# Pool value-split staging through a new scratch buffer, and the placement of TensorE waits ahead of the output transposes

A Trainium2 kernel in raw Bass, reviewed for correctness before it was run.

## The reference

~~~python
import numpy as np
import jax
import jax.numpy as jnp
def _softmax(x, axis=-1):
    return jax.nn.softmax(x, axis=axis)
def _gelu(x):
    return jax.nn.gelu(x, approximate=True)
def _silu(x):
    return jax.nn.silu(x)
def _sigmoid(x):
    return jax.nn.sigmoid(x)
def _layernorm(x, axis=-1, eps=1e-05):
    m = jnp.mean(x, axis=axis, keepdims=True)
    v = jnp.var(x, axis=axis, keepdims=True)
    return (x - m) / jnp.sqrt(v + eps)
def _scatter_add(tgt, idx, src, axis=0):
    return tgt.at[idx].add(src)
def _segment_sum(src, seg, n):
    return jax.ops.segment_sum(src, seg, n)
kernel_name = 'mk_seq_postln_d1_jaxref_r8_f0b7d1'
def setup_inputs(seed: int=0):
    np.random.seed(seed)
    _w = jnp.asarray
    def _L0_attn_setup():
        import jax, jax.numpy as jnp
        import numpy as np
        def _sin_rpe(Lq, d_model, dtype):
            inv_freq = 1.0 / 10000.0 ** (jnp.arange(0, d_model, 2, dtype=jnp.float32) / d_model)
            pos = jnp.arange(-(Lq - 1), Lq, dtype=jnp.float32)
            ang = pos[:, None] * inv_freq[None, :]
            emb = jnp.zeros((2 * Lq - 1, d_model), dtype=jnp.float32)
            emb = emb.at[:, 0::2].set(jnp.sin(ang)).at[:, 1::2].set(jnp.cos(ang))
            return emb.astype(dtype)
        def _rel_shift(x):
            B, H, Lq, Lr = x.shape
            xp = jnp.concatenate([jnp.zeros((B, H, Lq, 1), x.dtype), x], axis=-1)
            xp = xp.reshape(B, H, Lr + 1, Lq)
            return xp[:, :, 1:].reshape(B, H, Lq, Lr)[..., Lr - Lq:]
        key = jax.random.key(seed)
        ks = jax.random.split(key, 7)
        B, Lq, D, H = (1, 256, 128, 16)
        d_head = D // H
        s = 0.02
        return {'w': jax.random.normal(ks[0], (B, Lq, D), jnp.float32), 'Wq': jax.random.normal(ks[1], (D, D), jnp.float32) * s, 'Wk': jax.random.normal(ks[2], (D, D), jnp.float32) * s, 'Wv': jax.random.normal(ks[3], (D, D), jnp.float32) * s, 'Wr': jax.random.normal(ks[4], (D, D), jnp.float32) * s, 'u_bias': jax.random.normal(ks[5], (H, d_head), jnp.float32) * 0.02, 'v_bias': jax.random.normal(ks[6], (H, d_head), jnp.float32) * 0.02}
    _L0_attn_in = _L0_attn_setup()
    def _L0_ffn_setup():
        import jax, jax.numpy as jnp
        import numpy as np
        key = jax.random.key(seed)
        ks = jax.random.split(key, 7)
        B, N, D, F, E = (4, 256, 128, 512, 8)
        s_in = 1.0 / np.sqrt(D)
        s_ff = 1.0 / np.sqrt(F)
        return {'x': jax.random.normal(ks[0], (B, N, D), dtype=jnp.float32), 'Wg': jax.random.normal(ks[1], (D, E), dtype=jnp.float32) * s_in, 'bg': jnp.zeros((E,), dtype=jnp.float32), 'W1': jax.random.normal(ks[2], (E, D, F), dtype=jnp.float32) * s_in, 'b1': jnp.zeros((E, F), dtype=jnp.float32), 'W2': jax.random.normal(ks[3], (E, F, D), dtype=jnp.float32) * s_ff, 'b2': jnp.zeros((E, D), dtype=jnp.float32)}
    _L0_ffn_in = _L0_ffn_setup()
    _d = {'L0_attn_w': _L0_attn_in['w'], 'L0_attn_Wq': _L0_attn_in['Wq'], 'L0_attn_Wk': _L0_attn_in['Wk'], 'L0_attn_Wv': _L0_attn_in['Wv'], 'L0_attn_Wr': _L0_attn_in['Wr'], 'L0_attn_u_bias': _L0_attn_in['u_bias'], 'L0_attn_v_bias': _L0_attn_in['v_bias'], 'L0_ffn_Wg': _L0_ffn_in['Wg'], 'L0_ffn_bg': _L0_ffn_in['bg'], 'L0_ffn_W1': _L0_ffn_in['W1'], 'L0_ffn_b1': _L0_ffn_in['b1'], 'L0_ffn_W2': _L0_ffn_in['W2'], 'L0_ffn_b2': _L0_ffn_in['b2']}
    _x0 = _d['L0_attn_w']
    _d['L0_attn_w'] = jax.random.normal(jax.random.fold_in(jax.random.key(seed), 1), (16, 256, 128), dtype=_x0.dtype)
    del _x0
    return _d
def reference(L0_attn_w, L0_attn_Wq, L0_attn_Wk, L0_attn_Wv, L0_attn_Wr, L0_attn_u_bias, L0_attn_v_bias, L0_ffn_Wg, L0_ffn_bg, L0_ffn_W1, L0_ffn_b1, L0_ffn_W2, L0_ffn_b2):
    def _L0_attn_ref(w, Wq, Wk, Wv, Wr, u_bias, v_bias):
        import jax, jax.numpy as jnp
        import numpy as np
        def _sin_rpe(Lq, d_model, dtype):
            inv_freq = 1.0 / 10000.0 ** (jnp.arange(0, d_model, 2, dtype=jnp.float32) / d_model)
            pos = jnp.arange(-(Lq - 1), Lq, dtype=jnp.float32)
            ang = pos[:, None] * inv_freq[None, :]
            emb = jnp.zeros((2 * Lq - 1, d_model), dtype=jnp.float32)
            emb = emb.at[:, 0::2].set(jnp.sin(ang)).at[:, 1::2].set(jnp.cos(ang))
            return emb.astype(dtype)
        def _rel_shift(x):
            B, H, Lq, Lr = x.shape
            xp = jnp.concatenate([jnp.zeros((B, H, Lq, 1), x.dtype), x], axis=-1)
            xp = xp.reshape(B, H, Lr + 1, Lq)
            return xp[:, :, 1:].reshape(B, H, Lq, Lr)[..., Lr - Lq:]
        B, Lq, D = w.shape
        H, d_head = u_bias.shape
        scale = 1.0 / np.sqrt(d_head).astype(np.float32)
        r = _sin_rpe(Lq, D, w.dtype)
        q = (w @ Wq.T).reshape(B, Lq, H, d_head).transpose(0, 2, 1, 3)
        k = (w @ Wk.T).reshape(B, Lq, H, d_head).transpose(0, 2, 1, 3)
        v = (w @ Wv.T).reshape(B, Lq, H, d_head).transpose(0, 2, 1, 3)
        rp = (r @ Wr.T).reshape(2 * Lq - 1, H, d_head).transpose(1, 0, 2)
        AC = jnp.einsum('bhid,bhjd->bhij', q + u_bias[None, :, None, :], k)
        BD = jnp.einsum('bhid,hjd->bhij', q + v_bias[None, :, None, :], rp)
        BD = _rel_shift(BD)
        attn = jax.nn.softmax((AC + BD) * scale, axis=-1)
        out = jnp.einsum('bhij,bhjd->bhid', attn, v)
        return out.transpose(0, 2, 1, 3).reshape(B, Lq, D)
    def _L0_ffn_ref(x, Wg, bg, W1, b1, W2, b2):
        import jax, jax.numpy as jnp
        import numpy as np
        TOP_K = 2
        gate_scores = jax.nn.softmax(x @ Wg + bg, axis=-1)
        topk_scores, topk_idx = jax.lax.top_k(gate_scores, TOP_K)
        h = jax.nn.relu(jnp.einsum('bnd,edf->ebnf', x, W1) + b1[:, None, None, :])
        eo = jnp.einsum('ebnf,efd->ebnd', h, W2) + b2[:, None, None, :]
        eo_bne = jnp.transpose(eo, (1, 2, 0, 3))
        gathered = jnp.take_along_axis(eo_bne, topk_idx[..., None], axis=2)
        output = jnp.sum(topk_scores[..., None] * gathered, axis=2)
        return output
    x = L0_attn_w
    x = _layernorm(x + _L0_attn_ref(x, L0_attn_Wq, L0_attn_Wk, L0_attn_Wv, L0_attn_Wr, L0_attn_u_bias, L0_attn_v_bias), axis=-1)
    x = _layernorm(x + _L0_ffn_ref(x, L0_ffn_Wg, L0_ffn_bg, L0_ffn_W1, L0_ffn_b1, L0_ffn_W2, L0_ffn_b2), axis=-1)
    return x
_drawn_inputs = setup_inputs
def setup_inputs(seed=0):
    import zlib
    import numpy as np
    out = dict(_drawn_inputs(seed))
    spreads = {'L0_ffn_bg': (0.0, 0.1), 'L0_ffn_b1': (0.0, 0.275), 'L0_ffn_b2': (0.0, 0.1)}
    factors = {'L0_attn_Wq': 8.0,
     'L0_attn_Wk': 8.0,
     'L0_attn_Wr': 8.0,
     'L0_attn_u_bias': 8.0,
     'L0_attn_v_bias': 24.028}
    for name, (base, spread) in spreads.items():
        noise = np.random.default_rng([zlib.crc32(name.encode()), seed]).standard_normal(out[name].shape)
        drawn = base * np.exp(spread * noise) if base else spread * noise
        out[name] = jnp.asarray(drawn.astype(out[name].dtype))
    for name, factor in factors.items():
        out[name] = (out[name] * factor).astype(out[name].dtype)
    return out
~~~

## The kernel before

This version passed the check below.

Parts that the change does not touch are left out, as marked.

~~~python
from contextlib import ExitStack
import numpy as np
import concourse.bass as bass
from concourse import mybir
F32 = mybir.dt.float32
F32R = mybir.dt.float32r
ALU = mybir.AluOpType
ACT = mybir.ActivationFunctionType
AX = mybir.AxisListType
P = 128
B, L, D = 16, 256, 128
H = 16
DH = D // H
E, F = 8, 512
FC = F // P
TOK = B * L
SCALE = 1.0 / float(np.sqrt(np.float32(DH)))
EPS = 1e-5
NHI = 8
HALF = 2
LO = 16
SHIFT = HALF * LO
NREL = L + SHIFT
REL_PAD = 2 * L
GB = 2
NG = B // GB
STEP_TILES = 4
UNIT_STEPS = LO // STEP_TILES
PAIR = 2
PAIRS = H // PAIR
PAIR_UNITS = PAIR * HALF
PAIR_STEPS = PAIR_UNITS * UNIT_STEPS
STEPS = PAIRS * PAIR_STEPS
VG = 4
VQ = B // VG
VE = DH + 1
VW = 32
PV_LAG = UNIT_STEPS + 1
OUT_LAG = 2 * UNIT_STEPS + 1
TAIL = PV_LAG + 1
TILES = TOK // P
CHUNK = 512
CHUNKS = TOK // CHUNK
CT = CHUNK // P
HN = E * FC
def attention_moe_kernel(nc, w_tok, wT, WqT, WkT, WvT, WrT, u_bias, v_bias, sin_low, sin_up, ident_in, earlier_in,
                         sel_in, Wg, bg, W1, b1T, W2, b2, out):
    with ExitStack() as whole:
        def sem(name):
            return whole.enter_context(nc.semaphore(name))
        def alloc(stack, name, shape, dt=F32):
            return stack.enter_context(nc.sbuf_tensor(name, shape, dt))
        def psum(stack, name, shape):
            return stack.enter_context(nc.psum_tensor(name, shape, F32))
        q_rel_dram = nc.dram_tensor("q_rel_dram", [D, HALF, NHI, 2, 2, B * LO], F32).ap()
        q_key_dram = nc.dram_tensor("q_key_dram", [D, HALF, B, 2 * P], F32).ap()
        key_dram = nc.dram_tensor("key_dram", [D, B, 2 * L], F32).ap()
        rel_dram = nc.dram_tensor("rel_dram", [NHI, D, 2, 2, NREL], F32).ap()
        attn = alloc(whole, "attn", [P, TILES, D])
        x_sb = alloc(whole, "x_sb", [P, TILES, D])
        ident = alloc(whole, "ident", [P, P])
        att = ExitStack()
        v_all = alloc(att, "v_all", [P, TILES, H, DH + 1])
        q_rel = alloc(att, "q_rel", [P, HALF, 2, NHI, B, LO], F32R)
        q_key = alloc(att, "q_key", [P, HALF, 2, NHI, B, LO], F32R)
# ... lines 66 to 83 left out
        C_LOADS = 9
        STORES = 6
        with ExitStack() as st:
# ... lines 87 to 149 left out
                sp.wait_ge(rel_stored, 16 * NHI)
            @block.tensor
            def _(pe):
                pe.wait_ge(c_loaded, 16 * C_LOADS)
                for c in range(NG):
                    slot = c % 2
                    if c % 2 == 0:
                        pe.wait_ge(wt_loaded[c // 2], 16)
                    cols = wT_sb[:, c * CHUNK:(c + 1) * CHUNK]
                    if c >= 2:
                        pe.wait_ge(q_full, c - 1)
                    nc.tensor.matmul(q_ps[:, slot, :], wq_sb[:], cols, start=True, stop=True).then_inc(q_done, 1)
                    if c >= 2:
                        pe.wait_ge(k_full, c - 1)
                    nc.tensor.matmul(k_ps[:, slot, :], wk_sb[:], cols, start=True, stop=True).then_inc(k_done, 1)
                    if c >= 2:
                        pe.wait_ge(v_copied, c - 1)
                    for t in range(CT):
                        last = nc.tensor.matmul(v_ps[:, slot, t, :], cols[:, t * P:(t + 1) * P], wv_sb[:],
                                                start=True, stop=True)
                    last.then_inc(v_done, 1)
                    if c == 0:
                        for up in range(2):
                            last = nc.tensor.matmul(rel_ps[:, up, :], wr_sb[:], sins[:, up, :], start=True, stop=True)
                        last.then_inc(rel_done, 1)
            @block.scalar
            def _(act):
                act.wait_ge(biases_scaled, 1)
                for c in range(NG):
                    slot = c % 2
                    if c >= 2:
                        act.wait_ge(low_done, c - 1)
                        act.wait_ge(stored[slot], 16 * STORES * (c // 2))
                    act.wait_ge(q_done, c + 1)
                    src = q_ps[:, slot, :].rearrange("p (b i) -> p b i", b=GB)
                    nc.scalar.activation(full_u[:, slot], src, ACT.Identity, bias=bias[:, 2:3], scale=SCALE)
                    nc.scalar.activation(full_v[:, slot, :, 0:L], src, ACT.Identity,
                                         bias=bias[:, 3:4], scale=SCALE).then_inc(q_full, 1)
                    act.wait_ge(k_done, c + 1)
                    nc.scalar.copy(full_k[:, slot], k_ps[:, slot, :].rearrange("p (b i) -> p b i", b=GB)).then_inc(
                        k_full, 1)
                    act.wait_ge(q_full, c + 1)
                    act.wait_ge(k_full, c + 1)
                    for up in range(2):
                        for half in range(HALF):
                            nc.scalar.copy(stage_rel[:, slot, up, 0, half], rel_view(slot, up, half))
                    for half in range(HALF):
                        nc.scalar.copy(stage_q[:, slot, half, :, 0, :].rearrange("p b (h l) -> p b h l", h=NHI),
                                       key_view(slot, half))
                    nc.scalar.copy(stage_k[:, slot, :, 0, :], full_k[:, slot]).then_inc(high_done, 1)
                    if c == 0:
                        act.wait_ge(rel_done, 1)
                        nc.scalar.copy(rel_stage[:, :, 0, :], rel_ps[:]).then_inc(rel_high, 1)
            @block.vector
            def _(dve):
                nc.vector.memset(full_v[:, :, :, L:L + SHIFT], 0.0)
                nc.vector.memset(v_all[:, :, :, DH:DH + 1], 1.0)
                dve.wait_ge(c_loaded, 16 * C_LOADS)
                nc.vector.tensor_scalar(bias[:, 2:4], bias[:, 0:2], SCALE, None, ALU.mult).then_inc(biases_scaled, 1)
                for c in range(NG):
                    slot = c % 2
                    dve.wait_ge(v_done, c + 1)
                    nc.vector.tensor_copy(v_all[:, CT * c:CT * (c + 1), :, 0:DH],
                                          v_ps[:, slot].rearrange("p t (h d) -> p t h d", h=H)).then_inc(v_copied, 1)
                    dve.wait_ge(high_done, c + 1)
                    for up in range(2):
                        for half in range(HALF):
                            nc.vector.tensor_tensor(stage_rel[:, slot, up, 1, half], rel_view(slot, up, half),
                                                    stage_rel[:, slot, up, 0, half].bitcast(F32), ALU.subtract)
                    for half in range(HALF):
                        low = stage_q[:, slot, half, :, 1, :].rearrange("p b (h l) -> p b h l", h=NHI)
                        high = stage_q[:, slot, half, :, 0, :].bitcast(F32).rearrange("p b (h l) -> p b h l", h=NHI)
                        nc.vector.tensor_tensor(low, key_view(slot, half), high, ALU.subtract)
                    nc.vector.tensor_tensor(stage_k[:, slot, :, 1, :], full_k[:, slot],
                                            stage_k[:, slot, :, 0, :].bitcast(F32),
                                            ALU.subtract).then_inc(low_done, 1)
                    if c == 0:
                        dve.wait_ge(rel_high, 1)
                        nc.vector.tensor_tensor(rel_stage[:, :, 1, :], rel_ps[:],
                                                rel_stage[:, :, 0, :].bitcast(F32),
                                                ALU.subtract).then_inc(rel_low, 1)
            @block.gpsimd
            def _(pool):
                nc.gpsimd.memset(q_rel[:].bitcast(F32), 0.0)
                nc.gpsimd.memset(q_key[:].bitcast(F32), 0.0)
        q_loaded = [sem(f"q_loaded{i}") for i in range(HALF)]
        head_loaded = [sem(f"head_loaded{i}") for i in range(PAIR)]
        x_loaded = sem("x_loaded")
        scores_done = sem("scores_done")
        max_done = sem("max_done")
        exp_done = sem("exp_done")
        turned = sem("turned")
        pv_done = sem("pv_done")
        o_copied = sem("o_copied")
        o_turned = sem("o_turned")
        recip_done = sem("recip_done")
        o_scaled = sem("o_scaled")
        v_padded = sem("v_padded")
        v_high = sem("v_high")
        v_ready = sem("v_ready")
        turned_high = sem("turned_high")
        turned_low = sem("turned_low")
        low_moved = sem("low_moved")
        summed = sem("summed")
        Q_LOADED = 16 * (NHI + B)
        HEAD_LOADED = 16 * 2
        with ExitStack() as st:
            probsT = alloc(st, "probsT", [P, 2, 2, 2, NHI, B, LO], F32R)
            probs = alloc(st, "probs", [P, 2, STEP_TILES, L])
            v_head = alloc(st, "v_head", [P, PAIR, TILES, VW], F32R)
            o_sb = alloc(st, "o_sb", [VW, VG, P])
            neg_max = alloc(st, "neg_max", [P, 2, STEP_TILES])
            low_sums = alloc(st, "low_sums", [P, B, VE])
            sums = alloc(st, "sums", [P, B, VE])
            recip = alloc(st, "recip", [P, B])
            s_ps = psum(st, "s_ps", [P, 2, STEP_TILES, L])
            t_ps = psum(st, "t_ps", [P, 2, 2, 2, P])
            o_ps = psum(st, "o_ps", [VW, VG, P])
            ot_ps = psum(st, "ot_ps", [P, B, VW])
            block = st.enter_context(nc.Block())
            def each_step(eng, step):
                for k in range(PAIR_STEPS):
                    step(0, k, k)
                with eng.Fori(1, PAIRS) as pair:
                    for k in range(PAIR_STEPS):
                        step(pair, k, PAIR_STEPS + k)
                for k in range(TAIL):
                    step(PAIRS, k, STEPS + k)
            def turned_views(unit, v, c):
                lo = (v % UNIT_STEPS) * STEP_TILES + 2 * c
                return [probsT[:, unit % 2, part, :, :, :, lo:lo + 2].rearrange("p j h b t -> p t j (h b)")
                        for part in range(2)]
            @block.sync
            def _(sp):
                def load_pair(pair, first):
                    for k in range(PAIR_UNITS):
                        hd = k // HALF
                        half = k % HALF
                        rows = bass.ds(pair * (PAIR * DH) + hd * DH, DH)
                        if not (first and k < 2):
                            sp.wait_ge(scores_done, pair * PAIR_STEPS + (k - 1) * UNIT_STEPS)
                        if half == 0:
                            sp.dma_start(
                                keys[:, hd].bitcast(F32).rearrange("p a x -> p (a x)"),
                                key_dram[rows].rearrange("d b x -> b d x")).then_inc(head_loaded[hd], 16)
                            sp.dma_start(
                                rel[:, hd].bitcast(F32).rearrange("p a x -> p (a x)"),
                                rel_dram[:, rows].rearrange("h d u a x -> h (d u) (a x)")).then_inc(
                                    head_loaded[hd], 16)
                        for hi in range(NHI):
                            r = hi * 2 * DH
                            sp.dma_start(
                                q_rel[r:r + 2 * DH, half, :, hi].bitcast(F32).rearrange("p a b x -> p a (b x)"),
                                q_rel_dram[rows, half, hi].rearrange("d u a x -> d u (a x)")).then_inc(
                                    q_loaded[half], 16)
                        for b in range(B):
                            sp.dma_start(
                                q_key[b * DH:(b + 1) * DH, half, :, :, b].bitcast(F32).rearrange(
                                    "p a h x -> p (a h) x"),
                                q_key_dram[rows, half, b].rearrange("d (a x) -> d a x", x=LO)).then_inc(
                                    q_loaded[half], 16)
                load_pair(0, True)
                sp.dma_start(x_sb[:], w_tok.rearrange("t p d -> p t d")).then_inc(x_loaded, 16)
                with sp.Fori(1, PAIRS) as pair:
                    load_pair(pair, False)
            @block.gpsimd
            def _(pool):
                nc.gpsimd.memset(v_head[:].bitcast(F32), 0.0).then_inc(v_padded, 1)
                pool.wait_ge(v_padded, 1)
                def values(pair, first):
                    for hd in range(PAIR):
                        if not first:
                            pool.wait_ge(pv_done, pair * PAIR_STEPS + (hd - 1) * HALF * UNIT_STEPS)
                        full = v_all[:, :, bass.ds(pair * PAIR + hd, 1), :].rearrange("p t h d -> p t (h d)")
                        nc.gpsimd.tensor_copy(v_head[:, hd, :, 0:VE], full).then_inc(v_high, 1)
                        pool.wait_ge(v_high, pair * PAIR + (hd + 1))
                        nc.gpsimd.tensor_tensor(v_head[:, hd, :, VE:2 * VE], full,
                                                v_head[:, hd, :, 0:VE].bitcast(F32),
                                                ALU.subtract).then_inc(v_ready, 1)
                values(0, True)
                with pool.Fori(1, PAIRS) as pair:
                    values(pair, False)
            @block.tensor
            def _(pe):
                def scores(pair, k, at):
                    unit = k // UNIT_STEPS
                    half = unit % HALF
                    hd = unit // HALF
                    if k % UNIT_STEPS == 0:
                        pe.wait_ge(q_loaded[half], pair * (PAIR * Q_LOADED) + (unit // HALF + 1) * Q_LOADED)
                        if half == 0:
                            pe.wait_ge(head_loaded[hd], pair * HEAD_LOADED + HEAD_LOADED)
                    if at >= 2:
                        pe.wait_ge(exp_done, pair * PAIR_STEPS + (k - 1))
                    for t in range(STEP_TILES):
                        lo = (k % UNIT_STEPS) * STEP_TILES + t
                        start = SHIFT - 1 - (half * LO + lo)
                        q_r = [q_rel[:, half, x, :, :, lo].rearrange("p h b -> p (h b)") for x in range(2)]
                        r = [rel[:, hd, x, start:start + L] for x in range(2)]
                        q_k = [q_key[:, half, x, :, :, lo].rearrange("p h b -> p (h b)") for x in range(2)]
                        ks = [keys[:, hd, x, :] for x in range(2)]
                        o = s_ps[:, k % 2, t, :]
                        nc.tensor.matmul(o, q_r[0], r[0], start=True, stop=False)
                        nc.tensor.matmul(o, q_r[0], r[1], start=False, stop=False)
                        nc.tensor.matmul(o, q_r[1], r[0], start=False, stop=False)
                        nc.tensor.matmul(o, q_k[0], ks[0], start=False, stop=False)
                        nc.tensor.matmul(o, q_k[0], ks[1], start=False, stop=False)
                        last = nc.tensor.matmul(o, q_k[1], ks[0], start=False, stop=True)
                    last.then_inc(scores_done, 1)
                def turn_out(pair, k, at):
                    v = k - PV_LAG - 1
                    q = v % UNIT_STEPS
                    pe.wait_ge(o_copied, pair * PAIR_STEPS + (v + 1))
                    if q == 0 and at > PV_LAG + UNIT_STEPS:
                        pe.wait_ge(o_scaled, pair * PAIR_UNITS + v // UNIT_STEPS)
                    for g in range(VG):
                        last = nc.tensor.transpose(ot_ps[:, q * VG + g, :], o_sb[:, g, :], ident[0:VW, 0:VW])
                    last.then_inc(o_turned, 1)
                def values(pair, k, at):
                    v = k - PV_LAG
                    q = v % UNIT_STEPS
                    unit = v // UNIT_STEPS
                    hd = (unit // HALF) % PAIR
                    if q == 0:
                        pe.wait_ge(turned_low, pair * (2 * PAIR_STEPS) + 2 * (v + UNIT_STEPS))
                        pe.wait_ge(v_ready, pair * PAIR + (unit // HALF + 1))
                    if at > PV_LAG:
                        pe.wait_ge(o_copied, pair * PAIR_STEPS + v)
                    for g in range(VG):
                        b = q * VG + g
                        for n in range(4):
                            part, jh = n // 2, n % 2
                            last = nc.tensor.matmul(o_ps[:, g, :], v_head[:, hd, 2 * b + jh, :],
                                                    probsT[:, unit % 2, part, jh, :, b, :], start=n == 0, stop=n == 3)
                    last.then_inc(pv_done, 1)
                def turn_probs(pair, k, at):
                    pe.wait_ge(exp_done, pair * PAIR_STEPS + k)
                    for c in range(2):
                        if at >= 2:
                            pe.wait_ge(turned_low, pair * (2 * PAIR_STEPS) + (2 * (k - 1) + c - 1))
                        for t in range(2):
                            for jh in range(2):
                                last = nc.tensor.transpose(t_ps[:, c, t, jh, :],
                                                           probs[:, (k - 1) % 2, 2 * c + t, jh * P:(jh + 1) * P],
                                                           ident[:])
                        last.then_inc(turned, 1)
                def step(pair, k, at):
                    if at < STEPS:
                        scores(pair, k, at)
                    if PV_LAG < at <= STEPS + PV_LAG:
                        turn_out(pair, k, at)
                    if PV_LAG <= at < STEPS + PV_LAG:
                        values(pair, k, at)
                    if 1 <= at <= STEPS:
                        turn_probs(pair, k, at)
                each_step(pe, step)
            @block.vector
            def _(dve):
                def step(pair, k, at):
                    if at < STEPS:
                        dve.wait_ge(scores_done, pair * PAIR_STEPS + (k + 1))
                        nc.vector.tensor_reduce(neg_max[:, k % 2, :], s_ps[:, k % 2], axis=AX.X, op=ALU.max,
                                                negate=True).then_inc(max_done, 1)
                    if 1 <= at <= STEPS:
                        v = k - 1
                        unit = v // UNIT_STEPS
                        for c in range(2):
                            dve.wait_ge(turned_high, pair * (2 * PAIR_STEPS) + (2 * v + c + 1))
                            high, low = turned_views(unit, v, c)
                            nc.vector.tensor_tensor(low, t_ps[:, c],
                                                    high.bitcast(F32), ALU.subtract).then_inc(turned_low, 1)
                    if at >= OUT_LAG and (k - OUT_LAG) % UNIT_STEPS == 0:
                        n = (k - OUT_LAG) // UNIT_STEPS
                        dve.wait_ge(o_turned, pair * PAIR_STEPS + (n + 1) * UNIT_STEPS)
                        nc.vector.tensor_copy(low_sums[:], ot_ps[:, :, VE:2 * VE]).then_inc(low_moved, 1)
                        dve.wait_ge(low_moved, pair * PAIR_UNITS + (n + 1))
                        nc.vector.tensor_tensor(sums[:], ot_ps[:, :, 0:VE], low_sums[:], ALU.add).then_inc(summed, 1)
                        dve.wait_ge(summed, pair * PAIR_UNITS + (n + 1))
                        nc.vector.reciprocal(recip[:], sums[:, :, DH]).then_inc(recip_done, 1)
                        dve.wait_ge(recip_done, pair * PAIR_UNITS + (n + 1))
                        head_cols = bass.ds(pair * (PAIR * DH) + (n // HALF) * DH, DH)
                        dst = attn[:].rearrange("p (b a) d -> p b a d", a=HALF)[:, :, n % HALF, head_cols]
                        nc.vector.tensor_tensor(dst, sums[:, :, 0:DH], recip[:].unsqueeze(2).to_broadcast([P, B, DH]),
                                                ALU.mult).then_inc(o_scaled, 1)
                each_step(dve, step)
            @block.scalar
            def _(act):
                def step(pair, k, at):
                    if at < STEPS:
                        act.wait_ge(max_done, pair * PAIR_STEPS + (k + 1))
                        if at >= 2:
                            act.wait_ge(turned, pair * (2 * PAIR_STEPS) + 2 * (k - 1))
                        for t in range(STEP_TILES):
                            last = nc.scalar.activation(probs[:, k % 2, t, :], s_ps[:, k % 2, t, :], ACT.Exp,
                                                        bias=neg_max[:, k % 2, t:t + 1], scale=1.0)
                        last.then_inc(exp_done, 1)
                    if 1 <= at <= STEPS:
                        v = k - 1
                        unit = v // UNIT_STEPS
                        for c in range(2):
                            if v % UNIT_STEPS == 0 and c == 0 and at > 2 * UNIT_STEPS:
                                act.wait_ge(pv_done, pair * PAIR_STEPS + (unit - 1) * UNIT_STEPS)
                            act.wait_ge(turned, pair * (2 * PAIR_STEPS) + (2 * v + c + 1))
                            high, low = turned_views(unit, v, c)
                            nc.scalar.copy(high, t_ps[:, c]).then_inc(turned_high, 1)
                    if PV_LAG <= at < STEPS + PV_LAG:
                        v = k - PV_LAG
                        act.wait_ge(pv_done, pair * PAIR_STEPS + (v + 1))
                        if at > PV_LAG:
                            act.wait_ge(o_turned, pair * PAIR_STEPS + v)
                        nc.scalar.copy(o_sb[:], o_ps[:]).then_inc(o_copied, 1)
                each_step(act, step)
        att.close()
        more_loaded = sem("more_loaded")
        chain = sem("chain")
        var_ready = sem("var_ready")
        root_done = sem("root_done")
        normed = sem("normed")
        x_turned = sem("x_turned")
        x_high = sem("x_high")
        x_low = sem("x_low")
        x_copied = sem("x_copied")
        w1_high = sem("w1_high")
        w2_loaded = sem("w2_loaded")
        w2_high = sem("w2_high")
        logits_done = sem("logits_done")
        shifted = sem("shifted")
        exp_gates = sem("exp_gates")
        gates_split = sem("gates_split")
        g_turned = sem("g_turned")
        g_copied = sem("g_copied")
        MORE = 7
        ffn = ExitStack()
        w2h = alloc(ffn, "w2h", [P, E, FC, D], F32R)
        w2l = alloc(ffn, "w2l", [P, E, FC, D], F32R)
        w1h = alloc(ffn, "w1h", [P, E, F], F32R)
        w1l = alloc(ffn, "w1l", [P, E, F], F32R)
        b1_sb = alloc(ffn, "b1_sb", [P, HN])
        xh = alloc(ffn, "xh", [P, TOK], F32R)
        xl = alloc(ffn, "xl", [P, TOK], F32R)
        gT = alloc(ffn, "gT", [2 * E, TOK], F32R)
        sel = alloc(ffn, "sel", [2 * E, E, P], F32R)
        b2_sb = alloc(ffn, "b2_sb", [2 * E, D])
        with ExitStack() as st:
            w1_sb = alloc(st, "w1_sb", [P, E, F])
            w2_sb = alloc(st, "w2_sb", [P, E, FC, D])
            sel_raw = alloc(st, "sel_raw", [2 * E, E, P])
            wg_sb = alloc(st, "wg_sb", [P, E])
            bg_sb = alloc(st, "bg_sb", [P, E])
            earlier = alloc(st, "earlier", [P, E * E])
            stats = alloc(st, "stats", [P, TILES, 6])
            mv = alloc(st, "mv", [P, TILES, 2])
            var = alloc(st, "var", [P, TILES])
            root = alloc(st, "root", [P, TILES])
            rstd = alloc(st, "rstd", [P, TILES])
            xfull = alloc(st, "xfull", [P, 2, CT, P])
            logit = alloc(st, "logit", [P, TILES, E])
            gate = alloc(st, "gate", [P, TILES, E])
            red = alloc(st, "red", [P, 3, TILES])
            above = attn[:, :, 0:E * E].rearrange("p t (a b) -> p t a b", a=E)
            equal = attn[:, :, E * E:2 * E * E].rearrange("p t (a b) -> p t a b", a=E)
            rank = alloc(st, "rank", [P, TILES, E])
            gate_split = alloc(st, "gate_split", [P, TILES, E, 2])
            xt_ps = psum(st, "xt_ps", [P, 4, CT, P])
            l_ps = psum(st, "l_ps", [P, 512])
# ... lines 515 to 517 left out
            def _(sp):
# ... lines 519 to 526 left out
                sp.dma_start(w2_sb[:], W2.rearrange("e (c p) d -> p e c d", p=P)).then_inc(w2_loaded, 16)
            @block.gpsimd
            def _(pool):
                pool.wait_ge(w1_high, 1)
                nc.gpsimd.tensor_tensor(w1l[:], w1_sb[:], w1h[:].bitcast(F32), ALU.subtract)
                pool.wait_ge(w2_loaded, 16)
                nc.gpsimd.tensor_copy(w2h[:], w2_sb[:]).then_inc(w2_high, 1)
                pool.wait_ge(w2_high, 1)
                nc.gpsimd.tensor_tensor(w2l[:], w2_sb[:], w2h[:].bitcast(F32), ALU.subtract)
            @block.vector
            def _(dve):
# ... lines 538 to 543 left out
                link(nc.vector.tensor_tensor(attn[:], attn[:], x_sb[:], ALU.add))
                for t in range(TILES):
                    last = nc.vector.bn_stats(stats[:, t, :], attn[:, t, :])
                link(last)
                for t in range(TILES):
                    last = nc.vector.bn_aggr(mv[:, t, :], stats[:, t, :])
                link(last)
                nc.vector.tensor_scalar(var[:], mv[:, :, 1], EPS, None, ALU.add).then_inc(var_ready, 1)
                dve.wait_ge(root_done, 1)
                link(nc.vector.reciprocal(rstd[:], root[:]))
                for t in range(TILES):
                    nc.vector.tensor_scalar(x_sb[:, t, :], attn[:, t, :], mv[:, t, 0:1], rstd[:, t:t + 1],
                                            ALU.subtract, ALU.mult).then_inc(normed, 1)
# ... lines 557 to 565 left out
                dve.wait_ge(logits_done, CHUNKS)
                link(nc.vector.tensor_tensor(logit[:], l_ps[:, 0:TILES * E].rearrange("p (t e) -> p t e", e=E),
                                             bg_sb[:].unsqueeze(1).to_broadcast([P, TILES, E]), ALU.add))
                link(nc.vector.tensor_reduce(red[:, 0], logit[:], axis=AX.X, op=ALU.max))
                nc.vector.tensor_tensor(logit[:], logit[:], red[:, 0].unsqueeze(2).to_broadcast([P, TILES, E]),
                                        ALU.subtract).then_inc(shifted, 1)
                dve.wait_ge(exp_gates, 1)
                link(nc.vector.tensor_reduce(red[:, 1], gate[:], axis=AX.X, op=ALU.add))
                link(nc.vector.reciprocal(red[:, 2], red[:, 1]))
                link(nc.vector.tensor_tensor(gate[:], gate[:], red[:, 2].unsqueeze(2).to_broadcast([P, TILES, E]),
                                             ALU.mult))
                for e in range(E):
                    mine = gate[:, :, e:e + 1].to_broadcast([P, TILES, E])
                    nc.vector.tensor_tensor(above[:, :, e, :], gate[:], mine, ALU.is_gt)
                    last = nc.vector.tensor_tensor(equal[:, :, e, :], gate[:], mine, ALU.is_equal)
                link(last)
                equal_flat = attn[:, :, E * E:2 * E * E]
                link(nc.vector.tensor_tensor(equal_flat, equal_flat,
                                             earlier[:].unsqueeze(1).to_broadcast([P, TILES, E * E]), ALU.mult))
                link(nc.vector.tensor_tensor(equal_flat, equal_flat, attn[:, :, 0:E * E],
                                             ALU.add))
# ... lines 587 to 656 left out
        LAGH = 3
        OUT_AT = 12
        LINKS = 3
        with ExitStack() as st:
# ... lines 661 to 687 left out
            def _(pe):
# ... lines 689 to 695 left out
                def chunk(pair, s, before, now):
# ... lines 697 to 701 left out
                    for n in range(HN + LAGH):
                        if n < HN:
                            e = n // FC
                            part = slice((n % FC) * P, (n % FC + 1) * P)
                            if before or n >= 4:
                                pe.wait_ge(h_full_done, c * HN + (n - 3))
                            if n == 0 and before:
                                pe.wait_ge(gate_read, c * E)
                            if n == 2:
# ... lines 711 to 724 left out
                        if n >= LAGH:
                            m = n - LAGH
                            e = m // FC
                            pe.wait_ge(h_low_done, c * HN + (m + 1))
                            if m % FC == 0 and (before or e >= 2):
                                pe.wait_ge(y_gated, c * E + (e - 1))
                            o = y_ps[:, e % 2, :]
# ... lines 732 to 736 left out
                            last.then_inc(h_used, 1)
                        if n == OUT_AT and before:
                            turn(c, s)
                each_chunk(pe, chunk)
            @block.scalar
            def _(act):
# ... lines 743 to 745 left out
                def chunk(pair, s, before, now):
# ... lines 747 to 754 left out
                    for n in range(HN):
# ... lines 756 to 761 left out
                        if n % FC == 3:
# ... lines 763 to 765 left out
                            nc.scalar.copy(gate_sb[:, e % 2, :], spread_ps[:]).then_inc(gate_read, 1)
                        if n == OUT_AT + 8 and before:
                            root(c)
                each_chunk(act, chunk)
            @block.vector
            def _(dve):
# ... lines 772 to 798 left out
                def chunk(pair, s, before, now):
# ... lines 800 to 804 left out
                    for n in range(HN + FC):
# ... lines 806 to 818 left out
                        nc.vector.tensor_tensor(gated[:, e % 2, :], y_ps[:, e % 2, :], gate_sb[:, e % 2, :],
                                                ALU.mult).then_inc(y_gated, 1)
                        if e == 3 and before:
                            finish(c, s)
                        if e == 5 and before:
                            scale(pair, c, s)
                each_chunk(dve, chunk)
            @block.gpsimd
            def _(pool):
                def chunk(pair, s, before, now):
# ... lines 829 to 831 left out
                    for n in range(HN + FC):
                        if n < HN:
                            pool.wait_ge(h_full_done, c * HN + (n + 1))
                            if before or n >= 4:
                                pool.wait_ge(h_used, c * HN + (n - 3))
                            nc.gpsimd.tensor_tensor(h_low[:, n % 4, :], h_full[:, n % 2, :],
                                                    h_high[:, n % 4, :].bitcast(F32),
                                                    ALU.subtract).then_inc(h_low_done, 1)
# ... lines 840 to 845 left out
                        if before or e:
                            pool.wait_ge(acc_added, c * E + e)
                        nc.gpsimd.tensor_tensor(acc[:, s, :], acc[:, s, :], gated[:, e % 2, :],
                                                ALU.add).then_inc(acc_added, 1)
                each_chunk(pool, chunk)
# ... lines 851 to 872 left out
def kernel(L0_attn_w, L0_attn_Wq, L0_attn_Wk, L0_attn_Wv, L0_attn_Wr, L0_attn_u_bias, L0_attn_v_bias, L0_ffn_Wg,
# ... lines 874 to 881 left out
    arrays = {
        "w_tok": w.reshape(B, NHI, HALF, LO, D).transpose(0, 2, 1, 3, 4).reshape(TILES, P, D),
        "wT": w.reshape(TOK, D).T,
        "WqT": np.asarray(L0_attn_Wq).T,
# ... lines 886 to 893 left out
        "earlier_in": np.tile(np.tril(np.ones((E, E), np.float32), -1).reshape(1, E * E), (P, 1)),
# ... lines 895 to 904 left out
    args = [nc.dram_tensor(n, a.shape, F32, kind="ExternalInput").ap() for n, a in arrays.items()]
    out = nc.dram_tensor("out_dram", (TILES, P, D), F32, kind="ExternalOutput").ap()
# ... lines 907 to 911 left out
~~~

## The change

The Pool engine now stages each head's value columns into a compact buffer, `v_full`, next to the rounded high part. The subtract that forms the low part then reads a static, dense operand instead of a dynamic slice of `v_all`. On TensorE, the waits that guard the output transposes move into `await_out`, which runs before the last score tile of the step. The transposes can then follow the scores without a wait in between, and the tail steps, which have no scores, call `await_out` directly.

~~~diff
--- before.py
+++ after.py
@@ -256,8 +256,9 @@
         with ExitStack() as st:
             probsT = alloc(st, "probsT", [P, 2, 2, 2, NHI, B, LO], F32R)
             probs = alloc(st, "probs", [P, 2, STEP_TILES, L])
             v_head = alloc(st, "v_head", [P, PAIR, TILES, VW], F32R)
+            v_full = alloc(st, "v_full", [P, TILES, VE])
             o_sb = alloc(st, "o_sb", [VW, VG, P])
             neg_max = alloc(st, "neg_max", [P, 2, STEP_TILES])
             low_sums = alloc(st, "low_sums", [P, B, VE])
             sums = alloc(st, "sums", [P, B, VE])
@@ -320,11 +321,12 @@
                     for hd in range(PAIR):
                         if not first:
                             pool.wait_ge(pv_done, pair * PAIR_STEPS + (hd - 1) * HALF * UNIT_STEPS)
                         full = v_all[:, :, bass.ds(pair * PAIR + hd, 1), :].rearrange("p t h d -> p t (h d)")
-                        nc.gpsimd.tensor_copy(v_head[:, hd, :, 0:VE], full).then_inc(v_high, 1)
+                        nc.gpsimd.tensor_copy(v_head[:, hd, :, 0:VE], full)
+                        nc.gpsimd.tensor_copy(v_full[:], full).then_inc(v_high, 1)
                         pool.wait_ge(v_high, pair * PAIR + (hd + 1))
-                        nc.gpsimd.tensor_tensor(v_head[:, hd, :, VE:2 * VE], full,
+                        nc.gpsimd.tensor_tensor(v_head[:, hd, :, VE:2 * VE], v_full[:],
                                                 v_head[:, hd, :, 0:VE].bitcast(F32),
                                                 ALU.subtract).then_inc(v_ready, 1)
                 values(0, True)
                 with pool.Fori(1, PAIRS) as pair:
@@ -348,21 +350,24 @@
                         r = [rel[:, hd, x, start:start + L] for x in range(2)]
                         q_k = [q_key[:, half, x, :, :, lo].rearrange("p h b -> p (h b)") for x in range(2)]
                         ks = [keys[:, hd, x, :] for x in range(2)]
                         o = s_ps[:, k % 2, t, :]
+                        if t == STEP_TILES - 1 and at > PV_LAG:
+                            await_out(pair, k, at)
                         nc.tensor.matmul(o, q_r[0], r[0], start=True, stop=False)
                         nc.tensor.matmul(o, q_r[0], r[1], start=False, stop=False)
                         nc.tensor.matmul(o, q_r[1], r[0], start=False, stop=False)
                         nc.tensor.matmul(o, q_k[0], ks[0], start=False, stop=False)
                         nc.tensor.matmul(o, q_k[0], ks[1], start=False, stop=False)
                         last = nc.tensor.matmul(o, q_k[1], ks[0], start=False, stop=True)
                     last.then_inc(scores_done, 1)
+                def await_out(pair, k, at):
+                    v = k - PV_LAG - 1
+                    pe.wait_ge(o_copied, pair * PAIR_STEPS + (v + 1))
+                    if v % UNIT_STEPS == 0 and at > PV_LAG + UNIT_STEPS:
+                        pe.wait_ge(o_scaled, pair * PAIR_UNITS + v // UNIT_STEPS)
                 def turn_out(pair, k, at):
-                    v = k - PV_LAG - 1
-                    q = v % UNIT_STEPS
-                    pe.wait_ge(o_copied, pair * PAIR_STEPS + (v + 1))
-                    if q == 0 and at > PV_LAG + UNIT_STEPS:
-                        pe.wait_ge(o_scaled, pair * PAIR_UNITS + v // UNIT_STEPS)
+                    q = (k - PV_LAG - 1) % UNIT_STEPS
                     for g in range(VG):
                         last = nc.tensor.transpose(ot_ps[:, q * VG + g, :], o_sb[:, g, :], ident[0:VW, 0:VW])
                     last.then_inc(o_turned, 1)
                 def values(pair, k, at):
@@ -396,8 +401,10 @@
                 def step(pair, k, at):
                     if at < STEPS:
                         scores(pair, k, at)
                     if PV_LAG < at <= STEPS + PV_LAG:
+                        if at >= STEPS:
+                            await_out(pair, k, at)
                         turn_out(pair, k, at)
                     if PV_LAG <= at < STEPS + PV_LAG:
                         values(pair, k, at)
                     if 1 <= at <= STEPS:
~~~

## The check

The check is the build for the chip, then a run in the instruction-level simulator with its race detector on. The run must end, and the outputs must be finite and agree with the reference within bounds. The ways it can end:

A. it passes
B. a data race: two accesses to the same memory (SBUF, PSUM or DRAM) that nothing orders, a PSUM bank conflict among them
C. a semaphore race: a wait that different increments can meet, or an increment or clear that is not ordered with a wait and can change what the wait sees
D. deadlock or hang: instructions wait on each other for ever, whether the build finds the cycle, the simulator stops, or the run times out
E. NaN or inf turns up in an output or on the way
F. wrong values: finite, but they differ from the reference by more than the check allows
G. a read of memory that was never written or still holds another tile's data, or an access out of bounds
H. the build refuses the kernel: no space, an operand or instruction that the hardware rules do not allow, or a check of the builder such as low-precision accumulation
I. the chip stops the program with an error

## The review, before the run

**Hoisted TensorE waits: deadlock.** Constants: UNIT_STEPS=4, PAIR_STEPS=16, PV_LAG=5, STEPS=128, TAIL=6.
- At absolute step a, `await_out` needs `o_copied >= a-5`. ScalarE reaches that count at the end of its step a-1.
- That ScalarE step needs `scores_done` a, `turned` 2(a-1), `pv_done` a-5 and `o_turned` a-6. TensorE has issued all of these by the end of its own step a-1.
- `o_scaled` is waited for at a=6+4u, for the value u. VectorE produces it at step 5+4u = a-1, from `o_turned >= 4u`, which TensorE step a-1 supplies.
- Nothing behind the hoisted wait is needed to satisfy it, so no cycle forms.

**Coverage of the moved wait.** Steps 6 to 127 take it inside `scores`. Steps 128 to 133 take it through `if at >= STEPS`. In the loop, `v` is negative for small k, but Python `%` and `//` give the same counts as before. `await_out` is defined after `scores` but before any call.

**PSUM.** `s_ps` takes 4 banks, `t_ps` 2, `o_ps` 1 and `ot_ps` 1, which makes 8, unchanged. `ot_ps` is rewritten only after `o_scaled`. `o_sb` is read only after `o_copied` and rewritten only after `o_turned`. A wait moved earlier on the same queue still covers every later instruction.

**`v_head`.** The high copy no longer increments anything. The next Pool instruction increments `v_high`, and one increment per head still meets `pair * PAIR + (hd + 1)`. A later instruction's completion standing for an earlier one already appears in the version that passed: ScalarE writes `full_u` without an increment, and `q_full` sits on the following activation. TensorE reads `v_head` after `v_ready`, and its reuse is held by `pv_done`.

**`v_full`.** There is one slot for all 16 heads. The writer is `nc.gpsimd.tensor_copy(v_full[:], full)` and the reader is the subtract that increments `v_ready`.
- Read after write: closed by `pool.wait_ge(v_high, ...)`.
- Write after read: in `values(0, True)`, head 1 has no wait before its copies. Its copy into `v_full` follows head 0's subtract with only queue order between them. Pool never waits on `v_ready`.
- In the loop, pair 1 head 0 waits for `pv_done >= 8`. That implies `v_ready >= 1` only, whereas the last reader of `v_full` was pair 0 head 1, which is `v_ready` 2. Pair 1 head 1 waits for `pv_done >= 16`, which implies 2, while the last reader is number 3. The wait is always one head short.

Each Q7 core serves its own 16 partitions and finishes its share of one instruction before the next (the Trainium skill, "GPSIMD Engine Reference"). Stale data is therefore unlikely, and the values should be right.

The detector is another matter. The surrounding code does not trust queue order on Pool: `v_high` orders a same-engine read after write. `v_padded` exists only to order the memset of `v_head` before a copy on the same engine. The visible code shows no same-engine write after read on Pool, VectorE or ScalarE that relies on queue order alone. `sums`, `recip` and `low_sums` are all ordered through semaphores. This reuse deserves the least trust. A wait for the previous `v_ready` count before the copy would close it.

**Space.** The visible tensors, plus 4096 B for `keys` and 4608 B for `rel` inferred from their use, come to 211168 B per partition. Adding 32·9·4 = 1152 B for `v_full` gives 212320, against about 212,800. It fits with about 500 B spare, unless padding is coarse.

**Numerics and reads.** `v_full` is a plain fp32 copy of the same values, with shape [P, 32, 9] on both sides. It is fully written before it is read.

Chances: A 0.38, B 0.50, C 0.01, D 0.03, E 0.01, F 0.01, G 0.01, H 0.04, I 0.01

Forecast: B

## The result

The version failed with a data race.

~~~text
RaceCondition: Single-core race (core 0)
WRITE(v_full) without proper synchronization with prior op READ(v_full) which is Pool instruction #11, but this WRITE is only synchronized with Pool instructions through #9.
Prior Instruction I-1077 :  PL TensorTensor wait:S[v_high]>=1 out=[dt.float32r@v_head_set+9:[[2048, 128], [32, 32], [1, 9]]] in=[dt.float32@v_full_set:[[288, 128], [1, 288]], dt.float32@v_head_set:[[2048, 128], [32, 32], [1, 9]]] op=AluOpType.subtract  update:S[v_ready]++1
Current Instruction I-1079 :  PL TensorCopy out=[dt.float32@v_full_set:[[288, 128], [1, 288]]] in=[dt.float32@v_all_set+9:[[4608, 128], [144, 32], [1, 9]]]  update:S[v_high]++1
~~~

## The repair

A later version passed the same check. Against the failing version:

~~~diff
--- before.py
+++ after.py
@@ -315,18 +315,20 @@
                     load_pair(pair, False)
             @block.gpsimd
             def _(pool):
                 nc.gpsimd.memset(v_head[:].bitcast(F32), 0.0).then_inc(v_padded, 1)
                 pool.wait_ge(v_padded, 1)
                 def values(pair, first):
                     for hd in range(PAIR):
                         if not first:
                             pool.wait_ge(pv_done, pair * PAIR_STEPS + (hd - 1) * HALF * UNIT_STEPS)
+                        if not (first and hd == 0):
+                            pool.wait_ge(v_ready, pair * PAIR + hd)
                         full = v_all[:, :, bass.ds(pair * PAIR + hd, 1), :].rearrange("p t h d -> p t (h d)")
                         nc.gpsimd.tensor_copy(v_head[:, hd, :, 0:VE], full)
                         nc.gpsimd.tensor_copy(v_full[:], full).then_inc(v_high, 1)
                         pool.wait_ge(v_high, pair * PAIR + (hd + 1))
                         nc.gpsimd.tensor_tensor(v_head[:, hd, :, VE:2 * VE], v_full[:],
                                                 v_head[:, hd, :, 0:VE].bitcast(F32),
                                                 ALU.subtract).then_inc(v_ready, 1)
                 values(0, True)
                 with pool.Fori(1, PAIRS) as pair:
~~~

## Why

The fault is a write after read on `v_full`, with nothing but Pool queue order between the two instructions.

The change gives all 16 heads one scratch buffer, `alloc(st, "v_full", [P, TILES, VE])`. Each head writes it with `nc.gpsimd.tensor_copy(v_full[:], full).then_inc(v_high, 1)` and reads it in the subtract that ends in `.then_inc(v_ready, 1)`. The only wait between them is `pool.wait_ge(v_high, pair * PAIR + (hd + 1))`, which orders the write before the read. Nothing orders the read before the next head's write.

The tool's message falls in the unrolled call `values(0, True)`:

1. Head 0 copies into `v_full`, which takes `v_high` to 1.
2. I-1077 is head 0's subtract. It waits for `v_high>=1`, reads `v_full_set` and writes `v_head_set+9`, which is `v_head[:, 0, :, VE:2 * VE]`.
3. Head 1 has no wait before its copies, because `if not first` is false.
4. I-1079 is head 1's copy. It reads `v_all_set+9`, the columns of head 1, and overwrites `v_full_set`.

The subtract is Pool instruction #11. Pool's last wait before I-1079 was for `v_high`, which the subtract does not increment, so the write is "only synchronized with Pool instructions through #9".

The loop has the same gap, although the message shows only the unrolled case.
- Pair 1 head 0 waits for `pv_done >= 16 - 8 = 8`. TensorE's values 0 to 7 wait for `v_ready >= 1` and no higher count of it, while the last reader of `v_full` is pair 0 head 1, which makes `v_ready` 2.
- Pair 1 head 1 waits for `pv_done >= 16`, which implies `v_ready >= 2`, while the last reader makes it 3.

The `pv_done` wait suits `v_head`, which has `PAIR` slots and so is reused two heads later. `v_full` has one slot and is reused after one head.

Before the change the subtract read `full`, a slice of `v_all` that this phase does not rewrite, so there was no such hazard.

The repair adds `pool.wait_ge(v_ready, pair * PAIR + hd)` before the copies, skipped for the very first head. With n = pair·2 + hd, exactly n subtracts come before head n. The wait therefore asks for 1 at pair 0 head 1, for 2 at pair 1 head 0, and for 15 at pair 7 head 1. Each count is reached only when the previous subtract is complete. `if not (first and hd == 0):` omits a wait for 0.

This cures the missing order on every trip. It adds a real dependency on the reader's completion, and the check is not weakened.

The `await_out` lines have nothing to do with the fault: the repair leaves them alone, and that version passed. It also leaves the `v_head` copy without an increment of its own.

Two points stay open. The count behind #9 cannot be rebuilt from the print. A second slot in `v_full` would also match the `pv_done` wait, but that is not run, and by the review's inferred space count it would not fit.

## On a chip

Probably only the checker objects. The Trainium skill, "GPSIMD Engine Reference", states that each Q7 core serves its own 16 partitions and starts the next instruction after finishing its share of the last, and both accesses cover `v_full` over the same partitions, so each core should have read its part before overwriting it. This is an inference from that page and the code; no chip run is shown, and the page measures only the hazard across different cores.

## The review in hindsight

The review was right. The deciding step was to treat the new buffer as a reuse problem and follow it in both directions: "Its copy into `v_full` follows head 0's subtract with only queue order between them. Pool never waits on `v_ready`." That is the pair of instructions the tool printed, and the wait the review proposed, on the previous `v_ready` count, is the one the repair added.

The step that carried it from a suspicion to a forecast was reading the surrounding code for what it trusts. `v_padded` and `v_high` exist only to order Pool against itself, and `sums`, `recip` and `low_sums` are also ordered by semaphores. The check of the loop, "The wait is always one head short", also ruled out that `pv_done` covered the buffer by way of TensorE.

The moved waits looked like the larger part of the change. The review closed them with step counts, and the repaired version passed with them unchanged. No real flaw stands out.

## What to carry to other kernels

When a change adds a scratch buffer to a loop, check two orders: write before read, and read before the next write. Count the buffer's slots, and check that the waits before the write, taken together, imply completion of the reader that last used that slot; a wait that suits a two-slot buffer can be one use short for a one-slot buffer. The race detector did not accept program order on the Pool queue for a write after read, so look for a wait or an explicit drain before the write that implies the reader's completion.
